# A change to a kernel

A Trainium2 kernel in raw Bass. Each change is traced through the code before it is run; then its result is given, and at the end why.

## The inputs

From the reference program:

~~~python
kernel_name = 'mk_gnn_preln_d4_gnn_r8_113cc4'
~~~

The reference program's inputs, by name, type and shape:

~~~text
x: float32 [12500, 64]
src: int32 [400000]
dst: int32 [400000]
edge_weight: float32 [400000]
L0_gnn_W1: float32 [128, 64]
L0_gnn_b1: float32 [64]
L0_gnn_W2: float32 [64, 64]
L0_gnn_b2: float32 [64]
L1_gnn_W: float32 [64, 64]
L1_gnn_b: float32 [64]
L2_gnn_W1: float32 [128, 64]
L2_gnn_b1: float32 [64]
L2_gnn_W2: float32 [128, 64]
L2_gnn_b2: float32 [64]
L3_gnn_W_self: float32 [64, 64]
L3_gnn_b_self: float32 [64]
L3_gnn_W_neigh: float32 [64, 64]
L3_gnn_b_neigh: float32 [64]
~~~

## The kernel

This version passes the check below.

~~~python
import concourse.bass as bass
from concourse import mybir
from contextlib import ExitStack
N, E, D = 12500, 400000, 64
P = 128
TILES = -(-N // P)
ROWS = P * TILES
LANE = E // P
K = 25
R = 5
BLOCKS = LANE // K
ITERS = BLOCKS // R
HG = 5
HBUF = 5
CHUNK = 25
PIVOTS = LANE // CHUNK
NT = 7
NGROUPS = TILES // NT
ACC_SETS, ACC_PER_SET = 2, 5
FULL = 3.4028234663852886e38
LAST_ROWS = N - (P - 1) * TILES
BEYOND = 2.0 * E
def build(nc, x, src, dst, edge_weight, l0_w1, l0_b1, l0_w2, l0_b2, l1_w, l1_b,
          l2_w1, l2_b1, l2_w2, l2_b2, l3_ws, l3_bs, l3_wn, l3_bn, out):
    f32, bf16, i32 = mybir.dt.float32, mybir.dt.bfloat16, mybir.dt.int32
    ALU, ACT, AX = mybir.AluOpType, mybir.ActivationFunctionType, mybir.AxisListType
    assert N <= ROWS and E == P * LANE and LANE == K * R * ITERS and BLOCKS == R * ITERS
    ctx = ExitStack()
    with ctx:
        def sb(name, shape, dt=f32):
            return ctx.enter_context(nc.sbuf_tensor(name, shape, dt))
        def ps(name, shape):
            return ctx.enter_context(nc.psum_tensor(name, shape, f32))
        sems = {}
        def sem(name):
            if name not in sems:
                sems[name] = ctx.enter_context(nc.semaphore(name))
            return sems[name]
        def dram(name, shape, dt=f32):
            return nc.dram_tensor(name, shape, dt).ap()
        tab_edge_a = dram("tab_edge_a", (ROWS, D))
        tab_edge_b = dram("tab_edge_b", (ROWS, D))
        tab_gcn = dram("tab_gcn", (ROWS, D))
        tab_hop1 = dram("tab_hop1", (ROWS, D))
        tab_hop2 = dram("tab_hop2", (ROWS, D))
        tab_last = dram("tab_last", (ROWS, D))
        edge_rows = dram("edge_rows", (E, D))
        first_rows = dram("first_rows", (E, D))
        accs = [dram(f"acc{k}", (ROWS + P, D)) for k in range(ACC_SETS * ACC_PER_SET)]
        X = sb("X", [P, TILES, D])
        HM = sb("HM", [P, TILES, 2 * D])
        H, M = HM[:, :, 0:D], HM[:, :, D:2 * D]
        dst_f = sb("dst_f", [P, LANE])
        limit = dst_f
        keep = sb("keep", [P, LANE])
        ring = sb("ring", [P, R, K, D])
        fill = sb("fill", [P, R, K, D])
        idx = sb("idx", [P, R, K], i32)
        idx2 = sb("idx2", [P, R, K], i32)
        wblk = sb("wblk", [P, R, K])
        mblk = sb("mblk", [P, 2, K])
        srcf = sb("srcf", [P, K])
        dupc = sb("dupc", [P, K])
        dup1 = sb("dup1", [P, K])
        dup2 = sb("dup2", [P, K])
        dupjunk = sb("dupjunk", [P, 2, 4, P], bf16)
        hT = sb("hT", [P, 2, 512])
        eqw = sb("eqw", [P, 2, 4, P])
        oh_q = sb("oh_q", [P, HBUF, HG, P], bf16)
        oh_r = sb("oh_r", [P, HBUF, HG, TILES], bf16)
        hq, hr, ht = (sb(n, [P, PIVOTS]) for n in ("hq", "hr", "ht"))
        hi = sb("hi", [P, PIVOTS], i32)
        pivot = sb("pivot", [P, PIVOTS])
        ident = sb("ident", [P, P])
        before = sb("before", [P, P])
        earlier = sb("earlier", [P, P])
        iota_i = sb("iota_i", [P, P], i32)
        iota_b = sb("iota_b", [P, P], bf16)
        colp_i = sb("colp_i", [P, 2], i32)
        lane0 = sb("lane0", [P, 1])
        spare = sb("spare", [P, 1])
        ones = sb("ones", [P, TILES])
        w_ab = sb("w_ab", [D, 2 * D])
        w_diag = sb("w_diag", [P, P])
        w_gcn = sb("w_gcn", [D, D])
        w_hop1 = sb("w_hop1", [P, D])
        w_hop2 = sb("w_hop2", [P, D])
        node_f = sb("node_f", [P, TILES + 1])
        node_i = sb("node_i", [P, TILES + 1], i32)
        chunk_f = sb("chunk_f", [P, TILES + 1])
        chunk_i = sb("chunk_i", [P, TILES + 1], i32)
        edge0 = sb("edge0", [P, TILES + 1])
        w_lastT = sb("w_lastT", [D, 2 * D])
        w_last = sb("w_last", [P, D])
        bias = {n: sb("bias_" + n, [P, D]) for n in ("e1", "e2", "gcn", "hop1", "hop2", "last", "last2")}
        stat = {n: sb("stat_" + n, [P, TILES]) for n in
                ("mean", "var", "rstd", "deg", "has", "incl", "nsrc", "ndst", "inv", "tmp")}
        eps = sb("eps", [P, 1])
        start_i = sb("start_i", [P, TILES], i32)
        end_i = sb("end_i", [P, TILES], i32)
        fix_i = sb("fix_i", [P, 1], i32)
        first_i = sb("first_i", [P, 1], i32)
        prev_i = sb("prev_i", [P, 1], i32)
        col = {n: sb("col_" + n, [P, 1]) for n in
               ("first", "prev", "cnt", "cont", "whole", "k", "contL", "offs", "tot")}
        krow = sb("krow", [D, P])
        krowL = sb("krowL", [D, P])
        carryT = sb("carryT", [D, P + 1])
        tail = sb("tail", [P, D])
        fixrow = sb("fixrow", [P, D])
        zero_row = sb("zero_row", [P, D])
        lane_init = sb("lane_init", [P, D])
        tp = [ps(f"tp{k}", [P, 512]) for k in range(2)]
        om = [ps(f"om{k}", [P, 512]) for k in range(2)]
        hist = ps("hist", [P, TILES])
        pa = ps("pa", [P, P])
        pb = ps("pb", [P, P])
        chunks = ring[:, :, :, :].rearrange("p r k f -> p (r k) f")
        lanes = lambda a: a.rearrange("(p c) -> p c", p=P)
        lrows = lambda a: a.rearrange("(p c) f -> p c f", p=P)
        nrows = lambda a: a.rearrange("(p t) f -> p t f", p=P)
        src_l, dst_l, w_l = lanes(src), lanes(dst), lanes(edge_weight)
        flat = lambda a: a.rearrange("p a b -> p (a b)")
        brow = lambda b: b.rearrange("(a n) -> a n", a=1).partition_broadcast(P)
        def wait(e, name, n):
            if not (isinstance(n, int) and n <= 0):
                e.wait_ge(sem(name), n)
        def gate(e):
            e.sem_inc(sem("gate_" + e.engine.name), 1)
        def loop(e, body):
            body(0)
            with e.Fori(1, ITERS) as i:
                body(i)
        class Chain:
            def __init__(self, e, name):
                self.e, self.name, self.n = e, name, 0
            def __call__(self, ins):
                self.n += 1
                ins.then_inc(sem(self.name), 1)
                self.e.wait_ge(sem(self.name), self.n)
            def clear(self):
                self.e.sem_clear(sem(self.name))
                self.n = 0
        def bcast(ap2, n=D):
            return ap2.unsqueeze(2).broadcast_to([P, ap2.shape[1], n])
        def brow3(b, n):
            return b.unsqueeze(1).broadcast_to([P, n, D])
        SUB = [range(a, min(a + 4, NT)) for a in range(0, NT, 4)]
        assert len(SUB) % 2 == 0 and TILES == NT * NGROUPS
        MM = {n: k * NGROUPS * len(SUB) for k, n in enumerate(("ab", "gcn", "hop1", "hop2", "last"))}
        def batches(name, g):
            return [(MM[name] + g * len(SUB) + q, q % 2, [g * NT + t for t in ts]) for q, ts in enumerate(SUB)]
        def mm_tensor(e, name, g, c0, c1, rhs, m):
            kd = c1 - c0
            for n, u, ts in batches(name, g):
                wait(e, "mm_copied", n - 1)
                for k, t in enumerate(ts):
                    last = e.transpose(tp[u][0:kd, k * P:(k + 1) * P], HM[:, t, c0:c1], ident[:, :])
                last.then_inc(sem("mm_turned"), 1)
                wait(e, "mm_copied", n + 1)
                wait(e, "mm_taken", n - 1)
                for k, t in enumerate(ts):
                    last = e.matmul(om[u][:, k * m:(k + 1) * m], hT[0:kd, u, k * P:(k + 1) * P],
                                    rhs, start=True, stop=True)
                last.then_inc(sem("mm_done"), 1)
        def mm_scalar(e, name, g, kd):
            for n, u, ts in batches(name, g):
                wait(e, "mm_turned", n + 1)
                wait(e, "mm_done", n - 1)
                e.activation(hT[0:kd, u, 0:len(ts) * P], tp[u][0:kd, 0:len(ts) * P], ACT.Copy)\
                    .then_inc(sem("mm_copied"), 1)
        def mm_vector(e, name, g, m, take):
            for n, u, ts in batches(name, g):
                wait(e, "mm_done", n + 1)
                take(om[u][:, 0:len(ts) * m].rearrange("p (n m) -> p n m", n=len(ts)), ts[0], len(ts))\
                    .then_inc(sem("mm_taken"), 1)
            e.wait_ge(sem("mm_taken"), n + 1)
        def norm_vector(e, chain, l, g):
            ts = slice(g * NT, (g + 1) * NT)
            xs, h, m = X[:, ts, :], H[:, ts, :], M[:, ts, :]
            mean, var, rstd = (stat[n][:, ts] for n in ("mean", "var", "rstd"))
            chain(e.tensor_reduce(out=mean, in_=xs, op=ALU.add, axis=AX.X))
            chain(e.tensor_scalar(mean, mean, 1.0 / D, None, ALU.mult))
            chain(e.tensor_tensor(h, xs, bcast(mean), ALU.subtract))
            chain(e.tensor_tensor(m, h, h, ALU.mult))
            e.tensor_reduce(out=var, in_=m, op=ALU.add, axis=AX.X).then_inc(sem("var"), 1)
            e.wait_ge(sem("std"), l * NGROUPS + g + 1)
            chain(e.reciprocal(rstd, rstd))
            chain(e.scalar_tensor_tensor(out=h, in0=h, scalar=0.0, in1=bcast(rstd), op0=ALU.max, op1=ALU.mult))
        def norm_scalar(e, l, g):
            ts = slice(g * NT, (g + 1) * NT)
            e.wait_ge(sem("var"), l * NGROUPS + g + 1)
            e.activation(stat["rstd"][:, ts], stat["var"][:, ts], ACT.Sqrt, bias=eps[:, 0:1], scale=1.0 / D)\
                .then_inc(sem("std"), 1)
        def divide(e, chain, val, n):
            q, r, t, ti = hq[:, 0:n], hr[:, 0:n], ht[:, 0:n], hi[:, 0:n]
            chain(e.tensor_scalar(ti, val, 1.0 / TILES, None, ALU.mult))
            chain(e.tensor_copy(q, ti))
            chain(e.scalar_tensor_tensor(out=r, in0=q, scalar=-float(TILES), in1=val, op0=ALU.mult, op1=ALU.add))
            chain(e.tensor_scalar(t, r, 0.0, None, ALU.is_lt))
            chain(e.tensor_tensor(q, q, t, ALU.subtract))
            chain(e.scalar_tensor_tensor(out=r, in0=t, scalar=float(TILES), in1=r, op0=ALU.mult, op1=ALU.add))
            chain(e.tensor_scalar(t, r, float(TILES), None, ALU.is_ge))
            chain(e.tensor_tensor(q, q, t, ALU.add))
            chain(e.scalar_tensor_tensor(out=r, in0=t, scalar=-float(TILES), in1=r, op0=ALU.mult, op1=ALU.add))
        def onehots(e, name, base, groups):
            for g in range(groups):
                k = g % HBUF
                wait(e, name + "_used", base + g - HBUF + 1)
                for c in range(HG):
                    j = g * HG + c
                    e.tensor_scalar(oh_q[:, k, c, :], iota_b[:, :], hq[:, j:j + 1], None, ALU.is_equal)
                    last = e.tensor_scalar(oh_r[:, k, c, :], iota_b[:, 0:TILES], hr[:, j:j + 1], None, ALU.is_equal)
                last.then_inc(sem(name + "_made"), 1)
        def count_tensor(e, name, base, groups, first):
            for g in range(groups):
                k = g % HBUF
                wait(e, name + "_made", base + g + 1)
                for c in range(HG):
                    last = e.matmul(hist[:, :], oh_q[:, k, c, :], oh_r[:, k, c, :],
                                    start=first and g == 0 and c == 0, stop=c == HG - 1,
                                    skip_group_check=True)
                last.then_inc(sem(name + "_used"), 1)
        PGRP = PIVOTS // HG
        def gather_slot(e, l, i, r, table):
            wait(e, f"indexed{r}", i * 16 + (l * 16 * ITERS + 16))
            gate(e)
            for j in range(K):
                e.indirect_dma_start(out=ring[:, r, j, :], out_offset=None, in_=table[:, :],
                                     in_offset=bass.IndirectOffsetOnAxis(ap=idx[:, r, j:j + 1], axis=0))\
                    .then_inc(sem(f"gathered{l}_{r}"), 16)
        def pass_index(e, l, i, r):
            wait(e, f"gathered{l}_{r}", i * (16 * K))
            gate(e)
            wait(e, "scanned", l * BLOCKS if isinstance(i, int) else i * R + (l * BLOCKS + r - R + 2))
            gate(e)
            wait(e, f"stored{r}", i * 16 + l * 16 * ITERS)
            gate(e)
            e.dma_start(idx[:, r, :], src_l[:, bass.ds((i * R + r) * K, K)]).then_inc(sem(f"indexed{r}"), 16)
        def pass_store(e, l, i, r):
            wait(e, "scanned", i * R + (l * BLOCKS + r + 1))
            e.dma_start(lrows(edge_rows)[:, bass.ds((i * R + r) * K, K), :], ring[:, r, :, :])\
                .then_inc(sem(f"stored{r}"), 16)
        def load_masks(e, chain, i, r):
            chain(e.tensor_copy(mblk[:, 0, :], keep[:, bass.ds((i * R + r) * K, K)]))
        def scan_columns(e, chain, buf, b, r, mask, op0, op1, cols, other=None):
            for n, j in enumerate(cols):
                prev = buf[:, r, j - 1, :] if j else buf[:, (r - 1) % R, K - 1, :]
                if isinstance(b, int) and b + j == 0:
                    prev = zero_row[:, :]
                this = buf[:, r, j, :] if other is None else other[:, n * D:(n + 1) * D]
                chain(e.scalar_tensor_tensor(out=buf[:, r, j, :], in0=prev, scalar=mask[:, j:j + 1],
                                             in1=this, op0=op0, op1=op1))
        def sum_pass_vector(e, l):
            chain = Chain(e, "v_loop")
            def body(i):
                for r in range(R):
                    load_masks(e, chain, i, r)
                    wait(e, f"gathered{l}_{r}", i * (16 * K) + 16 * K)
                    scan_columns(e, chain, ring, i * R + r, r, mblk[:, 0, :], ALU.mult, ALU.add, range(K))
                    chain.clear()
                    e.sem_inc(sem("scanned"), 1)
            loop(e, body)
        def fix_tensor(e, l):
            e.wait_ge(sem("tailed"), l + 1)
            e.transpose(pa[0:D, 0:P], tail[:, :], ident[:, :]).then_inc(sem("tail_turned"), 1)
            e.wait_ge(sem("carried"), l + 1)
            e.transpose(pb[:, 0:D], carryT[:, 0:P], ident[0:D, 0:D]).then_inc(sem("carry_turned"), 1)
        def fix_vector(e, chain, l, op0, op1, row, colc):
            e.tensor_copy(tail[:, :], ring[:, R - 1, K - 1, :]).then_inc(sem("tailed"), 1)
            chain(e.memset(M, 0.0))
            e.sem_inc(sem("cleared"), 1)
            e.wait_ge(sem("tail_turned"), l + 1)
            e.tensor_tensor_scan(out=carryT[:, 1:P + 1], data0=row[:, :], data1=pa[0:D, 0:P], initial=0.0,
                                 op0=op0, op1=op1).then_inc(sem("carried"), 1)
            e.wait_ge(sem("carry_turned"), l + 1)
            e.wait_ge(sem("fix_read"), 16 * (l + 1))
            e.scalar_tensor_tensor(out=fixrow[:, :], in0=pb[:, 0:D], scalar=colc[:, 0:1], in1=fixrow[:, :],
                                   op0=op0, op1=op1).then_inc(sem("fix_made"), 1)
        def fix_gpsimd(e, l):
            for r in range(R):
                e.wait_ge(sem(f"stored{r}"), 16 * ITERS * (l + 1))
            e.indirect_dma_start(out=fixrow[:, :], out_offset=None, in_=edge_rows[:, :],
                                 in_offset=bass.IndirectOffsetOnAxis(ap=fix_i[:, 0:1], axis=0))\
                .then_inc(sem("fix_read"), 16)
            e.wait_ge(sem("fix_made"), l + 1)
            e.indirect_dma_start(out=edge_rows[:, :], out_offset=bass.IndirectOffsetOnAxis(ap=fix_i[:, 0:1], axis=0),
                                 in_=fixrow[:, :], in_offset=None).then_inc(sem("fix_written"), 16)
            e.wait_ge(sem("fix_written"), 16 * (l + 1))
            e.wait_ge(sem("cleared"), l + 1)
            for t in range(TILES):
                e.indirect_dma_start(out=M[:, t, :], out_offset=None, in_=edge_rows[:, :],
                                     in_offset=bass.IndirectOffsetOnAxis(ap=end_i[:, t:t + 1], axis=0),
                                     bounds_check=E - 1, oob_is_err=False).then_inc(sem(f"node_rows{t // NT}"), 16)
        def first_rows_gpsimd(e, k, table):
            for t in range(TILES):
                e.indirect_dma_start(out=first_rows[:, :],
                                     out_offset=bass.IndirectOffsetOnAxis(ap=start_i[:, t:t + 1], axis=0),
                                     in_=H[:, t, :], in_offset=None,
                                     bounds_check=E - 1, oob_is_err=False).then_inc(sem(f"placed{k}"), 16)
            e.indirect_dma_start(out=lane_init[:, :], out_offset=None, in_=table[:, :],
                                 in_offset=bass.IndirectOffsetOnAxis(ap=first_i[:, 0:1], axis=0))\
                .then_inc(sem(f"lane_read{k}"), 16)
        def lane_start_sync(e, k):
            e.wait_ge(sem(f"placed{k}"), 16 * TILES)
            e.wait_ge(sem(f"lane_read{k}"), 16)
            e.dma_start(lrows(first_rows)[:, 0, :], lane_init[:, :]).then_inc(sem(f"lane_placed{k}"), 16)
            e.wait_ge(sem(f"lane_placed{k}"), 16)
        def load_fill(e, l, i, r):
            if not isinstance(i, int):
                wait(e, f"filled{l}", i * R + (r - R + 2))
                gate(e)
            e.dma_start(fill[:, r, :, :], lrows(first_rows)[:, bass.ds((i * R + r) * K, K), :])\
                .then_inc(sem(f"first{l}_{r}"), 16)
        MAXQ = [list(range(a, min(a + 8, K))) for a in range(0, K, 8)]
        NQ = len(MAXQ)
        assert NQ % 2 == 0
        def pairs(cols):
            return [cols[a:a + 2] for a in range(0, len(cols), 2)]
        LASTQ = [list(range(a, min(a + 4, K))) for a in range(0, K, 4)]
        NL = len(LASTQ)
        def back(q):
            return next(m for m in range(1, NL + 1) if (q - m if q >= m else q - m + NL) % 2 == q % 2)
        GROUPS = R * K // ACC_PER_SET
        SET_GROUPS = [len(range(s, GROUPS, ACC_SETS)) for s in range(ACC_SETS)]
        def wait_slot_added(e, i, r):
            if not (isinstance(i, int) and i == 0):
                for s in range(ACC_SETS):
                    upto = len(range(s, (r + 1) * K // ACC_PER_SET, ACC_SETS))
                    wait(e, f"added{s}", i * (16 * ACC_PER_SET * SET_GROUPS[s])
                         - 16 * ACC_PER_SET * (SET_GROUPS[s] - upto))
        def acc_buf(g, k):
            t = (ring if g % 2 else fill)[:, :, :, :].rearrange("p r k f -> p (r k) f")
            return t[:, k * NT:(k + 1) * NT, :]
        block = ctx.enter_context(nc.Block())
        def store_table(e, l, table):
            for g in range(NGROUPS):
                ts = slice(g * NT, (g + 1) * NT)
                e.wait_ge(sem("table_made"), (l - 1) * NGROUPS + g + 1)
                e.dma_start(nrows(table)[:, ts, :], H[:, ts, :]).then_inc(sem(f"tab{l}"), 16)
        @block.sync
        def _(e):
            e.dma_start(keep[:, :].bitcast(i32), dst_l).then_inc(sem("dst_in"), 16)
            e.wait_ge(sem("const"), 1)
            e.dma_start(prev_i[1:P, :], dst_l[0:P - 1, LANE - 1:LANE], allow_slow_non_contiguous=True)\
                .then_inc(sem("dst_in"), 16)
            e.wait_ge(sem("x_padded"), 1)
            e.dma_start(X[0:P - 1, :, :], x[0:(P - 1) * TILES, :].rearrange("(p t) f -> p t f", t=TILES))\
                .then_inc(sem("x_in"), 16)
            e.dma_start(X[P - 1:P, 0:LAST_ROWS, :], x[(P - 1) * TILES:N, :].rearrange("(p t) f -> p t f", p=1))\
                .then_inc(sem("x_in"), 16)
            for tile, w in ((w_ab[:, 0:D], l0_w1[0:D, :]), (w_ab[:, D:2 * D], l0_w1[D:2 * D, :]),
                            (w_gcn[:, :], l1_w[:, :]), (w_hop1[:, :], l2_w1[:, :]), (w_hop2[:, :], l2_w2[:, :]),
                            (w_lastT[:, 0:D], l3_ws[:, :]), (w_lastT[:, D:2 * D], l3_wn[:, :]),
                            *((bias[n][:, :], brow(b)) for n, b in (
                                ("e1", l0_b1), ("e2", l0_b2), ("gcn", l1_b), ("hop1", l2_b1), ("hop2", l2_b2),
                                ("last", l3_bs), ("last2", l3_bn)))):
                e.dma_start(tile, w).then_inc(sem("w_in"), 16)
            e.wait_ge(sem("diag_clear"), 1)
            e.dma_start(w_diag[0:D, 0:D], l0_w2[:, :]).then_inc(sem("w_in"), 16)
            e.dma_start(w_diag[D:P, D:P], l0_w2[:, :]).then_inc(sem("w_in"), 16)
            for r in range(R):
                pass_index(e, 0, 0, r)
            for g in range(NGROUPS):
                ts = slice(g * NT, (g + 1) * NT)
                e.wait_ge(sem("ab_made"), g + 1)
                e.dma_start(nrows(tab_edge_b)[:, ts, :], M[:, ts, :]).then_inc(sem("tab0"), 16)
            e.dma_start(nrows(tab_edge_a), H).then_inc(sem("tab_a"), 16)
            lane_start_sync(e, 0)
            e.wait_ge(sem("acc_zeroed"), 16 * len(accs))
            for r in range(R):
                load_fill(e, 0, 0, r)
            with e.Fori(1, ITERS) as i:
                for r in range(R):
                    pass_index(e, 0, i, r)
                    load_fill(e, 0, i, r)
            for l, table in ((1, tab_gcn), (2, tab_hop1), (3, tab_hop2)):
                store_table(e, l, table)
                def body(i):
                    for r in range(R):
                        pass_index(e, l, i, r)
                loop(e, body)
            store_table(e, 4, tab_last)
            lane_start_sync(e, 1)
            def body4(i):
                for r in range(R):
                    wait(e, "messages", (i * R + (r - R + 1)) * NL)
                    gate(e)
                    load_fill(e, 4, i, r)
                    e.dma_start(idx[:, r, :], src_l[:, bass.ds((i * R + r) * K, K)]).then_inc(sem(f"first4_{r}"), 16)
                    e.dma_start(wblk[:, r, :], w_l[:, bass.ds((i * R + r) * K, K)]).then_inc(sem(f"first4_{r}"), 16)
            loop(e, body4)
            for s in range(ACC_SETS):
                e.wait_ge(sem(f"added{s}"), 16 * ACC_PER_SET * SET_GROUPS[s] * ITERS)
            for g in range(NGROUPS):
                ts = slice(g * NT, (g + 1) * NT)
                wait(e, "aggregated", 3 * NGROUPS + g - 1)
                for k, a in enumerate(accs):
                    e.dma_start(acc_buf(g, k), nrows(a[0:ROWS, :])[:, ts, :]).then_inc(sem(f"acc_in{g % 2}"), 16)
            e.wait_ge(sem("x_final"), 1)
            e.dma_start(out[0:(P - 1) * TILES, :].rearrange("(p t) f -> p t f", t=TILES), X[0:P - 1, :, :])\
                .then_inc(sem("x_out"), 16)
            e.dma_start(out[(P - 1) * TILES:N, :].rearrange("(p t) f -> p t f", p=1), X[P - 1:P, 0:LAST_ROWS, :])\
                .then_inc(sem("x_out"), 16)
            e.wait_ge(sem("x_out"), 32)
        @block.gpsimd
        def _(e):
            chain = Chain(e, "g_chain")
            chain(e.memset(ident[:, :], 0.0))
            chain(e.memset(before[:, :], 1.0))
            chain(e.memset(earlier[:, :], 1.0))
            chain(e.affine_select(out=ident[:, :], in_=ident[:, :], compare_op=ALU.not_equal, fill=1.0,
                                  base=0, pattern=[[-1, P]], channel_multiplier=1))
            chain(e.affine_select(out=before[:, :], in_=before[:, :], compare_op=ALU.is_gt, fill=0.0,
                                  base=0, pattern=[[1, P]], channel_multiplier=-1))
            chain(e.affine_select(out=earlier[:, :], in_=earlier[:, :], compare_op=ALU.is_gt, fill=0.0,
                                  base=0, pattern=[[-1, P]], channel_multiplier=1))
            chain(e.iota(iota_i[:, :], pattern=[[1, P]], base=0, channel_multiplier=0))
            chain(e.iota(colp_i[:, 0:1], pattern=[[0, 1]], base=0, channel_multiplier=LANE))
            chain(e.iota(colp_i[:, 1:2], pattern=[[0, 1]], base=ROWS, channel_multiplier=1))
            chain(e.memset(prev_i[:, :], -1))
            chain(e.iota(node_i[:, :], pattern=[[1, TILES + 1]], base=0, channel_multiplier=TILES))
            e.sem_inc(sem("const"), 1)
            e.wait_ge(sem("chunked"), 1)
            for t in range(TILES + 1):
                e.indirect_dma_start(out=chunks[:, t, 0:CHUNK].bitcast(i32), out_offset=None,
                                     in_=dst.rearrange("(c k) -> c k", k=CHUNK),
                                     in_offset=bass.IndirectOffsetOnAxis(ap=chunk_i[:, t:t + 1], axis=0))\
                    .then_inc(sem("chunks_in"), 16)
            e.wait_ge(sem("tab0"), 16 * NGROUPS)
            e.wait_ge(sem("placeable"), 1)
            for r in range(R):
                gather_slot(e, 0, 0, r, tab_edge_b)
            e.wait_ge(sem("tab_a"), 16)
            e.wait_ge(sem("zeroed"), 16 * (LANE // (R * K)))
            first_rows_gpsimd(e, 0, tab_edge_a)
            with e.Fori(1, ITERS) as i:
                for r in range(R):
                    gather_slot(e, 0, i, r, tab_edge_b)
            fix_gpsimd(e, 0)
            for l, table in ((1, tab_gcn), (2, tab_hop1), (3, tab_hop2)):
                e.wait_ge(sem(f"tab{l}"), 16 * NGROUPS)
                def body(i):
                    for r in range(R):
                        gather_slot(e, l, i, r, table)
                loop(e, body)
                fix_gpsimd(e, l)
            e.wait_ge(sem("tab4"), 16 * NGROUPS)
            first_rows_gpsimd(e, 1, tab_last)
            e.wait_ge(sem("acc_zeroed"), 16 * len(accs))
            def body4(i):
                for r in range(R):
                    wait(e, "messages", (i * R + r) * NL + NL)
                    wait(e, "targets", i * R + (r + 1))
                    gate(e)
                    for g in range(K // ACC_PER_SET):
                        G = r * (K // ACC_PER_SET) + g
                        s = G % ACC_SETS
                        n = i * SET_GROUPS[s] + G // ACC_SETS
                        if not (isinstance(n, int) and n == 0):
                            wait(e, f"added{s}", n * (16 * ACC_PER_SET))
                            gate(e)
                        for a in range(ACC_PER_SET):
                            j = g * ACC_PER_SET + a
                            e.indirect_dma_start(
                                out=accs[s * ACC_PER_SET + a][:, :],
                                out_offset=bass.IndirectOffsetOnAxis(ap=idx2[:, r, j:j + 1], axis=0),
                                in_=ring[:, r, j, :], in_offset=None, compute_op=ALU.add)\
                                .then_inc(sem(f"added{s}"), 16)
            loop(e, body4)
        @block.vector
        def _(e):
            chain = Chain(e, "v_chain")
            e.memset(fill[:, :, :, :], 0.0).then_inc(sem("fill_clear"), 1)
            e.memset(X[96:P, :, :], 0.0).then_inc(sem("x_padded"), 1)
            e.memset(w_diag[:, :], 0.0).then_inc(sem("diag_clear"), 1)
            chain(e.memset(zero_row[:, :], 0.0))
            e.wait_ge(sem("const"), 1)
            chain(e.tensor_copy(iota_b[:, :], iota_i[:, :]))
            chain(e.tensor_copy(lane0[:, :], colp_i[:, 0:1]))
            chain(e.tensor_copy(spare[:, :], colp_i[:, 1:2]))
            chain(e.memset(ones[:, :], 1.0))
            chain(e.memset(carryT[:, :], 0.0))
            chain(e.memset(eps[:, :], 1e-5))
            chain(e.tensor_copy(node_f[:, :], node_i[:, :]))
            def take_ab(p, t, n):
                e.tensor_tensor(H[:, t:t + n, :], p[:, :, 0:D], brow3(bias["e1"][:, :], n), ALU.add)
                return e.tensor_copy(M[:, t:t + n, :], p[:, :, D:2 * D])
            e.wait_ge(sem("dst_in"), 32)
            chain(e.tensor_copy(first_i[:, :], keep[:, 0:1].bitcast(i32)))
            chain(e.tensor_copy(dst_f[:, :], keep[:, :].bitcast(i32)))
            chain(e.tensor_copy(col["first"][:, :], first_i[:, :]))
            chain(e.tensor_copy(col["prev"][:, :], prev_i[:, :]))
            chain(e.tensor_tensor(keep[:, 1:LANE], dst_f[:, 1:LANE], dst_f[:, 0:LANE - 1], ALU.is_equal))
            chain(e.memset(keep[:, 0:1], 0.0))
            loop_chain = Chain(e, "v_loop")
            chain(e.tensor_copy(pivot[:, :], dst_f[:, 0:LANE:CHUNK]))
            divide(e, chain, pivot[:, :], PIVOTS)
            onehots(e, "hd", 0, PGRP)
            e.wait_ge(sem("hd_used"), PGRP)
            chain(e.tensor_scalar(oh_q[:, :, :, :].rearrange("p a b c -> p (a b c)")[:, 0:LANE], dst_f[:, :], col["first"][:, 0:1], 0.0, ALU.is_equal, ALU.add,
                                  accum_out=col["cnt"][:, :]))
            chain(e.tensor_scalar(limit[:, :], keep[:, :], 2.0, -1.0, ALU.mult, ALU.add))
            chain(e.tensor_scalar(limit[:, :], limit[:, :], FULL, None, ALU.mult))
            chain(e.scalar_tensor_tensor(out=fix_i[:, :], in0=col["cnt"][:, :], scalar=-1.0, in1=lane0[:, :],
                                         op0=ALU.add, op1=ALU.add))
            chain(e.tensor_tensor(col["cont"][:, :], col["first"][:, :], col["prev"][:, :], ALU.is_equal))
            chain(e.tensor_scalar(col["whole"][:, :], col["cnt"][:, :], float(LANE), None, ALU.is_equal))
            chain(e.tensor_tensor(col["k"][:, :], col["whole"][:, :], col["cont"][:, :], ALU.mult))
            chain(e.tensor_scalar(col["contL"][:, :], col["cont"][:, :], 2.0, -1.0, ALU.mult, ALU.add))
            chain(e.tensor_scalar(col["contL"][:, :], col["contL"][:, :], FULL, None, ALU.mult))
            chain(e.tensor_tensor_scan(out=stat["incl"][:, :], data0=ones[:, :], data1=hist[:, :],
                                       initial=0.0, op0=ALU.mult, op1=ALU.add))
            chain(e.tensor_copy(col["tot"][:, :], stat["incl"][:, TILES - 1:TILES]))
            e.sem_inc(sem("counted"), 1)
            e.wait_ge(sem("offset"), 1)
            chain(e.tensor_copy(col["offs"][:, :], pa[:, 0:1]))
            chain(e.tensor_copy(krow[:, :], pb[0:D, :]))
            chain(e.tensor_scalar(krowL[:, :], krow[:, :], 2.0, -1.0, ALU.mult, ALU.add))
            chain(e.tensor_scalar(krowL[:, :], krowL[:, :], FULL, None, ALU.mult))
            chain(e.tensor_copy(chunk_f[:, 0:1], col["offs"][:, :]))
            chain(e.tensor_scalar(chunk_f[:, 1:TILES + 1], stat["incl"][:, :], col["offs"][:, 0:1], None, ALU.add))
            chain(e.tensor_scalar(chunk_f[:, :], chunk_f[:, :], -1.0, 0.0, ALU.add, ALU.max))
            chain(e.tensor_copy(chunk_i[:, :], chunk_f[:, :]))
            e.sem_inc(sem("chunked"), 1)
            def place_nodes():
                e.wait_ge(sem("chunks_in"), 16 * (TILES + 1))
                mc = chunks[:, 0:TILES + 1, 0:CHUNK]
                chain(e.tensor_tensor(mc, mc.bitcast(i32), bcast(node_f[:, :], CHUNK), ALU.is_lt))
                chain(e.tensor_reduce(out=edge0[:, :], in_=mc, op=ALU.add, axis=AX.X))
                chain(e.scalar_tensor_tensor(out=edge0[:, :], in0=chunk_f[:, :], scalar=float(CHUNK), in1=edge0[:, :],
                                             op0=ALU.mult, op1=ALU.add))
                chain(e.tensor_tensor(stat["deg"][:, :], edge0[:, 1:TILES + 1], edge0[:, 0:TILES], ALU.subtract))
                chain(e.tensor_scalar(stat["has"][:, :], stat["deg"][:, :], 0.0, None, ALU.is_gt))
                chain(e.tensor_scalar(stat["tmp"][:, :], stat["has"][:, :], -BEYOND, BEYOND, ALU.mult, ALU.add))
                chain(e.tensor_tensor(start_i[:, :], stat["tmp"][:, :], edge0[:, 0:TILES], ALU.add))
                chain(e.scalar_tensor_tensor(out=end_i[:, :], in0=stat["tmp"][:, :], scalar=-1.0,
                                             in1=edge0[:, 1:TILES + 1], op0=ALU.add, op1=ALU.add))
                e.sem_inc(sem("placeable"), 1)
                chain(e.tensor_scalar(stat["deg"][:, :], stat["deg"][:, :], 1.0, None, ALU.max))
                chain(e.reciprocal(stat["inv"][:, :], stat["deg"][:, :]))
                e.sem_inc(sem("degrees"), 1)
            e.wait_ge(sem("w_in"), 16 * 16)
            chain(e.tensor_tensor(w_ab[:, 0:D], w_ab[:, 0:D], w_ab[:, D:2 * D], ALU.subtract))
            chain(e.tensor_tensor(bias["last"][:, :], bias["last"][:, :], bias["last2"][:, :], ALU.add))
            e.wait_ge(sem("x_in"), 32)
            for g in range(NGROUPS + 1):
                if g < NGROUPS:
                    norm_vector(e, chain, 0, g)
                    e.sem_inc(sem("normed"), 1)
                if g == NGROUPS - 2:
                    place_nodes()
                if g:
                    mm_vector(e, "ab", g - 1, 2 * D, take_ab)
                    e.sem_inc(sem("ab_made"), 1)
            def body0(i):
                for r in range(R):
                    b = i * R + r
                    load_masks(e, loop_chain, i, r)
                    loop_chain(e.tensor_copy(mblk[:, 1, :], limit[:, bass.ds(b * K, K)]))
                    wait(e, f"first0_{r}", i * 16 + 16)
                    scan_columns(e, loop_chain, fill, b, r, mblk[:, 0, :], ALU.mult, ALU.add, range(K))
                    e.sem_inc(sem("filled0"), 1)
                    wait(e, f"gathered0_{r}", i * (16 * K) + 16 * K)
                    loop_chain(e.tensor_tensor(ring[:, r, :, :], ring[:, r, :, :], fill[:, r, :, :], ALU.add))
                    e.sem_inc(sem("summed0"), 1)
                    loop_chain(e.tensor_copy(srcf[:, :], idx[:, r, :]))
                    divide(e, loop_chain, srcf[:, :], K)
                    onehots(e, "hs", b * (K // HG), K // HG)
                    for q, cols in enumerate(MAXQ):
                        wait(e, "products0", b * NQ + (q + 1))
                        scan_columns(e, loop_chain, ring, b, r, mblk[:, 1, :], ALU.min, ALU.max, cols, om[q % 2])
                        e.sem_inc(sem("taken0"), 1)
                    loop_chain.clear()
                    e.sem_inc(sem("scanned"), 1)
            loop(e, body0)
            fix_vector(e, chain, 0, ALU.min, ALU.max, krowL, col["contL"])
            e.wait_ge(sem("hs_used"), LANE // HG)
            chain(e.tensor_scalar(stat["nsrc"][:, :], hist[:, :], 1.0, None, ALU.max))
            e.sem_inc(sem("degrees"), 1)
            e.wait_ge(sem("rooted"), 2)
            chain(e.reciprocal(stat["nsrc"][:, :], stat["nsrc"][:, :]))
            chain(e.reciprocal(stat["ndst"][:, :], stat["ndst"][:, :]))
            for g in range(NGROUPS):
                ts = slice(g * NT, (g + 1) * NT)
                h, m, xs = H[:, ts, :], M[:, ts, :], X[:, ts, :]
                e.wait_ge(sem(f"node_rows{g}"), 16 * NT)
                chain(e.tensor_tensor(m, m, brow3(bias["e2"][:, :], NT), ALU.add))
                chain(e.tensor_tensor(h, m, m, ALU.subtract))
                chain(e.scalar_tensor_tensor(out=h.bitcast(i32), in0=h, scalar=0.0, in1=bcast(stat["has"][:, ts]),
                                             op0=ALU.is_equal, op1=ALU.mult))
                chain(e.tensor_tensor(m, m, xs, ALU.add))
                chain(e.copy_predicated(xs, h.bitcast(i32), m))
                norm_vector(e, chain, 1, g)
                chain(e.tensor_tensor(h, h, bcast(stat["nsrc"][:, ts]), ALU.mult))
                e.sem_inc(sem("table_made"), 1)
            sum_pass_vector(e, 1)
            def take_gcn(p, t, n):
                h, xs = H[:, t:t + n, :], X[:, t:t + n, :]
                chain(e.tensor_tensor(h, p, brow3(bias["gcn"][:, :], n), ALU.add))
                chain(e.scalar_tensor_tensor(out=h, in0=h, scalar=0.01, in1=h, op0=ALU.mult, op1=ALU.max))
                return e.tensor_tensor(xs, xs, h, ALU.add)
            def take_hop1(p, t, n):
                h = H[:, t:t + n, :]
                chain(e.tensor_tensor(h, p, brow3(bias["hop1"][:, :], n), ALU.add))
                return e.tensor_scalar(h, h, 0.0, None, ALU.max)
            def take_add(name):
                def take(p, t, n):
                    h, xs = H[:, t:t + n, :], X[:, t:t + n, :]
                    chain(e.tensor_tensor(h, p, brow3(bias[name][:, :], n), ALU.add))
                    return e.tensor_tensor(xs, xs, h, ALU.add)
                return take
            def nodes(l, name, factor, take, norm):
                fix_vector(e, chain, l, ALU.mult, ALU.add, krow, col["cont"])
                for g in range(NGROUPS + 1):
                    if g < NGROUPS:
                        ts = slice(g * NT, (g + 1) * NT)
                        e.wait_ge(sem(f"node_rows{g}"), 16 * NT * (l + 1))
                        chain(e.tensor_tensor(M[:, ts, :], M[:, ts, :], bcast(stat[factor][:, ts]), ALU.mult))
                        e.sem_inc(sem("aggregated"), 1)
                    if g:
                        mm_vector(e, name, g - 1, D, take)
                        if norm is not None:
                            norm_vector(e, chain, norm, g - 1)
                        e.sem_inc(sem("table_made"), 1)
            nodes(1, "gcn", "ndst", take_gcn, 2)
            sum_pass_vector(e, 2)
            nodes(2, "hop1", "inv", take_hop1, None)
            sum_pass_vector(e, 3)
            nodes(3, "hop2", "inv", take_add("hop2"), 3)
            e.wait_ge(sem("w_turned"), 1)
            chain(e.tensor_copy(w_last[:, :], pa[:, 0:D]))
            e.sem_inc(sem("w_copied"), 1)
            def body4(i):
                for r in range(R):
                    b = i * R + r
                    load_masks(e, loop_chain, i, r)
                    wait(e, f"first4_{r}", i * 48 + 48)
                    loop_chain(e.tensor_copy(srcf[:, :], idx[:, r, :]))
                    e.sem_inc(sem("numbered"), 1)
                    scan_columns(e, loop_chain, fill, b, r, mblk[:, 0, :], ALU.mult, ALU.add, range(K))
                    e.sem_inc(sem("filled4"), 1)
                    for q, cols in enumerate(LASTQ):
                        g = b * NL + q
                        wait(e, "spread", g + 1)
                        wait(e, "products4", b * NL + (q + 1 - back(q)))
                        wait(e, "matched", b * NL + (q + 1 - back(q)))
                        for k, j in enumerate(cols):
                            row = tp[q % 2][:, k * P:(k + 1) * P]
                            e.tensor_scalar(eqw[:, q % 2, k, :], row, srcf[:, j:j + 1], wblk[:, r, j:j + 1],
                                            ALU.is_equal, ALU.mult)
                            last = e.scalar_tensor_tensor(out=dupjunk[:, q % 2, k, :], in0=row, scalar=srcf[:, j:j + 1],
                                                          in1=earlier[:, :], op0=ALU.is_equal, op1=ALU.mult,
                                                          accum_out=dupc[:, j:j + 1])
                        last.then_inc(sem("matched"), 1)
                    wait(e, "matched", b * NL + NL)
                    loop_chain(e.tensor_scalar(dup1[:, :], dupc[:, :], 0.0, None, ALU.is_gt))
                    loop_chain(e.tensor_scalar(dup2[:, :], srcf[:, :], -1.0, spare[:, 0:1], ALU.mult, ALU.add))
                    loop_chain(e.tensor_tensor(dup2[:, :], dup2[:, :], dup1[:, :], ALU.mult))
                    wait_slot_added(e, i, r)
                    loop_chain(e.tensor_tensor(idx2[:, r, :], dup2[:, :], srcf[:, :], ALU.add))
                    loop_chain.clear()
                    e.sem_inc(sem("targets"), 1)
            loop(e, body4)
            for g in range(NGROUPS + 1):
                if g < NGROUPS:
                    m = M[:, g * NT:(g + 1) * NT, :]
                    e.wait_ge(sem(f"acc_in{g % 2}"), 16 * len(accs) * (g // 2 + 1))
                    chain(e.tensor_tensor(m, acc_buf(g, 0), acc_buf(g, 1), ALU.add))
                    for k in range(2, len(accs)):
                        chain(e.tensor_tensor(m, m, acc_buf(g, k), ALU.add))
                    e.sem_inc(sem("aggregated"), 1)
                if g:
                    mm_vector(e, "last", g - 1, D, take_add("last"))
            e.sem_inc(sem("x_final"), 1)
        @block.scalar
        def _(e):
            zero = fill[:, :, :, :].rearrange("p r k f -> p (r k) f")
            firsts = iter(range(0, LANE, R * K))
            def zero_part(c):
                e.dma_start(lrows(first_rows)[:, c:c + R * K, :], zero).then_inc(sem("zeroed"), 16)
            e.wait_ge(sem("fill_clear"), 1)
            for g in range(NGROUPS + 1):
                if g < NGROUPS:
                    norm_scalar(e, 0, g)
                    if g % 2:
                        zero_part(next(firsts))
                if g:
                    mm_scalar(e, "ab", g - 1, D)
            for c in firsts:
                zero_part(c)
            for a in accs:
                e.dma_start(a.rearrange("(p t) f -> p t f", p=P), zero[:, 0:TILES + 1, :])\
                    .then_inc(sem("acc_zeroed"), 16)
            e.wait_ge(sem("degrees"), 1)
            e.activation(stat["ndst"][:, :], stat["deg"][:, :], ACT.Sqrt).then_inc(sem("rooted"), 1)
            def body0(i):
                for r in range(R):
                    b = i * R + r
                    wait(e, "summed0", b + 1)
                    e.activation(ring[:, r, :, :], ring[:, r, :, :], ACT.Relu).then_inc(sem("relued0"), 1)
                    for q, cols in enumerate(MAXQ):
                        rows, w = (P, len(cols) // 2 * P) if len(cols) > 1 else (D, P)
                        wait(e, "turned0", b * NQ + (q + 1))
                        wait(e, "products0", b * NQ + (q - 1))
                        e.activation(hT[0:rows, q % 2, 0:w], tp[q % 2][0:rows, 0:w], ACT.Copy)\
                            .then_inc(sem("copied0"), 1)
                    pass_store(e, 0, i, r)
            loop(e, body0)
            e.wait_ge(sem("degrees"), 2)
            e.activation(stat["nsrc"][:, :], stat["nsrc"][:, :], ACT.Sqrt).then_inc(sem("rooted"), 1)
            for g in range(NGROUPS):
                norm_scalar(e, 1, g)
            for l, name, kd, norm in ((1, "gcn", D, 2), (2, "hop1", 2 * D, None), (3, "hop2", 2 * D, 3)):
                def body(i):
                    for r in range(R):
                        pass_store(e, l, i, r)
                loop(e, body)
                for g in range(NGROUPS):
                    mm_scalar(e, name, g, kd)
                    if norm is not None:
                        norm_scalar(e, norm, g)
            def body4(i):
                for r in range(R):
                    b = i * R + r
                    wait_slot_added(e, i, r)
                    for q, cols in enumerate(LASTQ):
                        wait(e, "products4", b * NL + (q + 1))
                        e.activation(ring[:, r, cols[0]:cols[-1] + 1, :],
                                     om[q % 2][:, 0:len(cols) * D].rearrange("p (k f) -> p k f", f=D), ACT.Copy)\
                            .then_inc(sem("messages"), 1)
            loop(e, body4)
            for g in range(NGROUPS):
                mm_scalar(e, "last", g, 2 * D)
        @block.tensor
        def _(e):
            e.wait_ge(sem("const"), 1)
            count_tensor(e, "hd", 0, PGRP, True)
            e.wait_ge(sem("counted"), 1)
            e.matmul(pa[:, 0:1], before[:, :], col["tot"][:, :], start=True, stop=True)
            e.matmul(pb[0:D, :], col["k"][:, 0:1].broadcast_to([P, D]), ident[:, :], start=True, stop=True)\
                .then_inc(sem("offset"), 1)
            for g in range(NGROUPS):
                e.wait_ge(sem("normed"), g + 1)
                mm_tensor(e, "ab", g, 0, D, w_ab[:, :], 2 * D)
            e.wait_ge(sem("placeable"), 1)
            def body0(i):
                for r in range(R):
                    b = i * R + r
                    wait(e, "relued0", b + 1)
                    for q, cols in enumerate(MAXQ):
                        wait(e, "copied0", b * NQ + (q - 1))
                        gate(e)
                        for k, c in enumerate(pairs(cols)):
                            m = len(c) * D
                            last = e.transpose(tp[q % 2][0:m, k * P:(k + 1) * P],
                                               ring[:, r, c[0]:c[-1] + 1, :], ident[:, :])
                        last.then_inc(sem("turned0"), 1)
                        wait(e, "copied0", b * NQ + (q + 1))
                        wait(e, "taken0", b * NQ + (q - 1))
                        for k, c in enumerate(pairs(cols)):
                            m = len(c) * D
                            last = e.matmul(om[q % 2][:, k * P:k * P + m], hT[0:m, q % 2, k * P:(k + 1) * P],
                                            w_diag[0:m, 0:m], start=True, stop=True)
                        last.then_inc(sem("products0"), 1)
                    count_tensor(e, "hs", b * (K // HG), K // HG, isinstance(i, int) and r == 0)
            loop(e, body0)
            fix_tensor(e, 0)
            for l, name, c0, rhs in ((1, "gcn", D, w_gcn), (2, "hop1", 0, w_hop1), (3, "hop2", 0, w_hop2)):
                fix_tensor(e, l)
                for g in range(NGROUPS):
                    e.wait_ge(sem("aggregated"), (l - 1) * NGROUPS + g + 1)
                    mm_tensor(e, name, g, c0, 2 * D, rhs[:, :], D)
            e.transpose(pa[:, 0:D], w_lastT[:, :], ident[0:D, 0:D]).then_inc(sem("w_turned"), 1)
            def spread(b, q, cols):
                wait(e, "matched", b * NL + (q + 1 - back(q)))
                for k, j in enumerate(cols):
                    last = e.matmul(tp[q % 2][:, k * P:(k + 1) * P], srcf[:, j:j + 1].broadcast_to([P, P]),
                                    ident[:, :], start=True, stop=True)
                last.then_inc(sem("spread"), 1)
            def body4(i):
                for r in range(R):
                    b = i * R + r
                    wait(e, "numbered", b + 1)
                    spread(b, 0, LASTQ[0])
                    for q, cols in enumerate(LASTQ):
                        if q + 1 < NL:
                            spread(b, q + 1, LASTQ[q + 1])
                        if q == 0:
                            wait(e, "filled4", b + 1)
                        wait(e, "matched", b * NL + (q + 1))
                        wait(e, "messages", b * NL + (q + 1 - back(q)))
                        for k, j in enumerate(cols):
                            last = e.matmul(om[q % 2][:, k * D:(k + 1) * D], eqw[:, q % 2, k, :],
                                            fill[:, r, j, :], start=True, stop=True)
                        last.then_inc(sem("products4"), 1)
            loop(e, body4)
            e.wait_ge(sem("w_copied"), 1)
            for g in range(NGROUPS):
                e.wait_ge(sem("aggregated"), 3 * NGROUPS + g + 1)
                mm_tensor(e, "last", g, 0, 2 * D, w_last[:, :], D)
_INS = ["x", "src", "dst", "edge_weight", "L0_gnn_W1", "L0_gnn_b1", "L0_gnn_W2", "L0_gnn_b2", "L1_gnn_W",
        "L1_gnn_b", "L2_gnn_W1", "L2_gnn_b1", "L2_gnn_W2", "L2_gnn_b2", "L3_gnn_W_self", "L3_gnn_b_self",
        "L3_gnn_W_neigh", "L3_gnn_b_neigh"]
def kernel(**inputs):
    import numpy as _np
    import concourse.bacc as _bacc
    from concourse import mybir as _mybir
    from concourse.bass_utils import run_bass_kernel_spmd as _run
    nc = _bacc.Bacc("TRN2", target_bir_lowering=False, num_devices=1)
    arrays, args = {}, []
    for name in _INS:
        a = _np.ascontiguousarray(inputs[name])
        arrays["in_" + name] = a
        args.append(nc.dram_tensor("in_" + name, a.shape, _mybir.dt.from_np(a.dtype), kind="ExternalInput").ap())
    args.append(nc.dram_tensor("out_0", (N, D), _mybir.dt.float32, kind="ExternalOutput").ap())
    build(nc, *args)
    return _run(nc, [arrays], core_ids=[0]).results[0]["out_0"]
~~~

## The check

Each version is built for the chip and then run in the instruction-level simulator with its race detector on. The run must end, and the outputs must be finite and agree with the reference within bounds. A version can fail by a data race, a semaphore race, a deadlock, NaN or inf, wrong values, a read of memory that it has not written, or a refusal by the build. The simulator fills memory that was never written with NaN and refuses most reads of bytes that still belong to an earlier tile.

## Change 1, to the kernel above

~~~diff
--- before.py
+++ after.py
@@ -253,6 +253,12 @@
                                              in1=this, op0=op0, op1=op1))
         def sum_pass_vector(e, l):
             chain = Chain(e, "v_loop")
+            chain(e.memset(M, 0.0))
+            if l == 2:
+                chain(e.memset(fill[:, :, :, :], 0.0))
+                e.sem_inc(sem("fill_clear"), 1)
+            chain.clear()
+            e.sem_inc(sem("cleared"), 1)
             def body(i):
                 for r in range(R):
                     load_masks(e, chain, i, r)
@@ -268,8 +274,6 @@
             e.transpose(pb[:, 0:D], carryT[:, 0:P], ident[0:D, 0:D]).then_inc(sem("carry_turned"), 1)
         def fix_vector(e, chain, l, op0, op1, row, colc):
             e.tensor_copy(tail[:, :], ring[:, R - 1, K - 1, :]).then_inc(sem("tailed"), 1)
-            chain(e.memset(M, 0.0))
-            e.sem_inc(sem("cleared"), 1)
             e.wait_ge(sem("tail_turned"), l + 1)
             e.tensor_tensor_scan(out=carryT[:, 1:P + 1], data0=row[:, :], data1=pa[0:D, 0:P], initial=0.0,
                                  op0=op0, op1=op1).then_inc(sem("carried"), 1)
@@ -367,7 +371,6 @@
                 e.dma_start(nrows(tab_edge_b)[:, ts, :], M[:, ts, :]).then_inc(sem("tab0"), 16)
             e.dma_start(nrows(tab_edge_a), H).then_inc(sem("tab_a"), 16)
             lane_start_sync(e, 0)
-            e.wait_ge(sem("acc_zeroed"), 16 * len(accs))
             for r in range(R):
                 load_fill(e, 0, 0, r)
             with e.Fori(1, ITERS) as i:
@@ -380,6 +383,13 @@
                     for r in range(R):
                         pass_index(e, l, i, r)
                 loop(e, body)
+                if l == 2:
+                    e.wait_ge(sem("fill_clear"), 2)
+                    for a in accs:
+                        e.dma_start(a.rearrange("(p t) f -> p t f", p=P),
+                                    fill[:, :, :, :].rearrange("p r k f -> p (r k) f")[:, 0:TILES + 1, :])\
+                            .then_inc(sem("acc_zeroed"), 16)
+            e.wait_ge(sem("acc_zeroed"), 16 * len(accs))
             store_table(e, 4, tab_last)
             lane_start_sync(e, 1)
             def body4(i):
@@ -573,6 +583,8 @@
                         e.sem_inc(sem("taken0"), 1)
                     loop_chain.clear()
                     e.sem_inc(sem("scanned"), 1)
+            chain(e.memset(M, 0.0))
+            e.sem_inc(sem("cleared"), 1)
             loop(e, body0)
             fix_vector(e, chain, 0, ALU.min, ALU.max, krowL, col["contL"])
             e.wait_ge(sem("hs_used"), LANE // HG)
@@ -680,18 +692,19 @@
             def zero_part(c):
                 e.dma_start(lrows(first_rows)[:, c:c + R * K, :], zero).then_inc(sem("zeroed"), 16)
             e.wait_ge(sem("fill_clear"), 1)
+            e.wait_ge(sem("x_in"), 32)
+            for _ in range(4):
+                zero_part(next(firsts))
             for g in range(NGROUPS + 1):
                 if g < NGROUPS:
                     norm_scalar(e, 0, g)
-                    if g % 2:
+                    if g < NGROUPS - 2:
                         zero_part(next(firsts))
                 if g:
                     mm_scalar(e, "ab", g - 1, D)
+            e.wait_ge(sem("tab0"), 16 * NGROUPS)
             for c in firsts:
                 zero_part(c)
-            for a in accs:
-                e.dma_start(a.rearrange("(p t) f -> p t f", p=P), zero[:, 0:TILES + 1, :])\
-                    .then_inc(sem("acc_zeroed"), 16)
             e.wait_ge(sem("degrees"), 1)
             e.activation(stat["ndst"][:, :], stat["deg"][:, :], ACT.Sqrt).then_inc(sem("rooted"), 1)
             def body0(i):
~~~

### Trace

1. Diff by hunk.
 - `sum_pass_vector` (l = 1, 2, 3): zeroes M first on `v_loop`; for l = 2 also zeroes `fill` and raises `fill_clear`; clears `v_loop`; raises `cleared`.
 - `fix_vector`: loses the memset of M and the `cleared` increment.
 - sync, layer 0: loses the `acc_zeroed` wait before `load_fill(e, 0, 0, r)`.
 - sync, layers 1 to 3: after the l = 2 loop, waits `fill_clear` 2 and zeroes the ten accs from `fill`; waits `acc_zeroed` before `store_table(e, 4, tab_last)`.
 - vector: `chain(e.memset(M, 0.0))` and `cleared` now stand just before `loop(e, body0)`.
 - scalar: waits `x_in` 32, spreads the `zero_part` calls differently, waits `tab0`, and no longer zeroes the accs.

2. Counts in the scalar hunk. LANE = 3125 and R*K = 125, so `firsts` has 25 entries. NGROUPS = 98/7 = 14. Four parts go out first, then g = 0..11 gives 12, and 9 remain for the last loop. The total is 25, and gpsimd waits `zeroed` 16*25 = 400. It closes; `next` never runs out.

3. Can the scalar waits hang? `x_in` reaches 32 by two sync DMAs that need `x_padded` from vector, which needs nothing of scalar. `tab0` 224 needs `ab_made` 14 from vector, which needs `std` 14 and `mm_done`, both fed by scalar before the `tab0` wait. Before its tab0 stores sync runs `pass_index(e, 0, 0, r)`, whose waits are zero or skipped for i = 0. No cycle arises.

4. `acc_zeroed` wait removed in layer 0. Did it also protect `fill`? Old acc DMAs read `fill`; they are gone there. The remaining early readers are the 25 zero parts. gpsimd waits `zeroed` 400, then `first_rows_gpsimd` raises `placed0`, and `lane_start_sync(e, 0)` waits `placed0` 16*98 before `load_fill`. So the overwrite of `fill` is ordered.

5. `fill` zeroed at l = 2. Previous users: body0 on vector, and the `first0_r` loads, each waited by body0. The vector memset follows in the same engine after many chained waits. Sync waits `fill_clear` >= 2; the first increment belongs to the opening memset, the second follows `chain(e.memset(fill...))`. The next writer is `load_fill(e, 4, ...)`, after `acc_zeroed` 160 and in sync program order. gpsimd also waits `acc_zeroed` 160 before accumulating. Nothing touches `fill` in l = 2 or 3, since the sum passes use `ring`. The source slice is 99 of 125 rows, and the acc has 12544 + 128 = 128*99 rows. This fits.

6. `v_loop` use. body0 ends each slot with `loop_chain.clear()`, so the semaphore is 0. The new chain counts 1 (or 2 for l = 2), waits for each, clears, sets n = 0, and body(i) starts from 0. Same engine, in order. Closed.

7. M zeroed at the head of l = 1, 2, 3. Before l = 1, M was read by vector only, with `var` answered through `std`. Before l = 2, the "gcn" transposes read `HM[:, t, D:2D]`; `mm_vector` waited `mm_done`, which follows `mm_copied` and therefore the transposes. l = 3 repeats that with hop1. The table stores read H, not M. gpsimd's `node_rows` writes come after `cleared` l+1, and `cleared` now reaches 1, 2, 3, 4 in vector order. Can `cleared` 2 arrive while layer 0 is gathering M? Vector waits every `node_rows{g}` before `sum_pass_vector(e, 1)`, so no.

8. M zeroed for layer 0. Who reads M just before? `take_ab` writes M with `e.tensor_copy(M[:, t:t + n, :], ...)`. Vector then does `e.sem_inc(sem("ab_made"), 1)`, and sync does `e.wait_ge(sem("ab_made"), g + 1)` followed by `e.dma_start(nrows(tab_edge_b)[:, ts, :], M[:, ts, :]).then_inc(sem("tab0"), 16)`. These DMAs read M from SBUF.
 Last trip, g = 14: `mm_vector(e, "ab", 13, ...)`, `ab_made` becomes 14, the for loop ends, body0 is only defined, and the next vector instruction is `chain(e.memset(M, 0.0))`, covering all 98 columns.
 Does vector wait for `tab0` anywhere before it? The waits on `tab0` are gpsimd's and the new scalar one, `e.wait_ge(sem("tab0"), 16 * NGROUPS)`. Vector's preceding waits are `mm_done`, `mm_taken`, `std`, `w_in`, `x_in` and, in `place_nodes`, `chunks_in`; none follows a tab0 store of group 13.
 In the old place the memset followed body0, whose `gathered0_r` waits come from gathers issued after gpsimd's `tab0` wait. That path is now after the memset.

9. Could scalar's `tab0` wait pass to vector indirectly? After it scalar issues zero parts and raises `rooted`, and vector waits `rooted` only after body0. Scalar's last `mm_copied` and `std` precede the wait. So no path carries it back.

10. Size of the exposure: group 13's store cannot start until sync sees `ab_made` 14, the same moment vector is free to start the memset. The Trainium skill's DMA page puts the landing of a DMA behind its completion semaphore, with a fixed cost near 2 µs, so the memset of 98*64 elements per partition overlaps it. The store reads M while zeros are written, with nothing ordering the two; tab_edge_b can also take zero rows.

11. Other places: the `x_in` wait in scalar only delays. `cleared` for layer 0 is raised once, and gpsimd waits 1. No operand rule is touched: memset on strided M stood in the old code on the same engine.

12. Forecast: the vector memset of M against the tab_edge_b DMA reads is unordered on every schedule, and the detector should meet it in layer 0, before any output compare. Zeroed messages giving wrong values would come second. Everything else closes.

Verdict before the run: it fails with a data race (chance of passing: 4 in 100).

### Result

The version failed with a data race.

~~~text
RaceCondition: Single-core race (core 0)
WRITE(HM) without proper synchronization with prior op READ(HM) that updates tab0 to 16, but this WRITE only waited on tab0 >= 0. The prior op is SDMA packets on HWDGE queue of SP (qSPDynamicHW) engines 0,1,2,3,4,5,6,7,8,9,10,11,12,13,14,15 (#25 on engine 0).
Prior Instruction I-96 :  SP DMACopy wait:S[ab_made]>=1 out=[dt.float32@tab_edge_b_set:[[6272, 128], [64, 7], [1, 64]]] in=[dt.float32@HM_set+64:[[12544, 128], [128, 7], [1, 64]]] queue=qSPDynamicHW mode=Copy oob_is_err=True cce_op=AluOpType.bypass single_packet=False ant_dge_precooked=True  update:S[tab0]+=16
Current Instruction I-8039 : DVE Memset out=[dt.float32@HM_set+64:[[12544, 128], [128, 98], [1, 64]]] mode=Const constant=0  update:S[v_chain]++1
~~~

## Trying a fix

Step 8 of the trace found it: I-8039, the memset of M before body0, waits for no `tab0` count, while I-96, the first group's `tab_edge_b` store, still reads HM at +64. All 14 stores are exposed, so the repair makes vector itself wait for 16 * 14 = 224.

~~~diff
--- before.py
+++ after.py
@@ -584,4 +584,5 @@
                     loop_chain.clear()
                     e.sem_inc(sem("scanned"), 1)
+            e.wait_ge(sem("tab0"), 16 * NGROUPS)
             chain(e.memset(M, 0.0))
             e.sem_inc(sem("cleared"), 1)
~~~

Each store adds 16, so 224 means that all fourteen have read M before the memset begins. Vector has already raised `ab_made` to 14, and sync needs nothing later from vector, so no deadlock follows. The later memsets of M run beside table stores of H in the same HM rows; those columns are disjoint. The deferred zeroing of the accumulators is the other untested part, but its counts of 2 and 160 close. Chance of passing: 86 in 100.

The patched version passed the check.

The run confirms that one wait for 224 suffices in the simulator; the patched version was not run on a chip. It cures the fault and keeps the clear ahead of body0, now ordered after the stores. The cause's "still reads HM" overstates: the message shows missing order, not overlap in time. The try's "sync needs nothing later from vector" holds for these stores only: the later `pass_index` and `load_fill` calls wait for `scanned` and `filled0`. Its "the other untested part" counts too few: beside the later clears, which it names, and the accumulators, the `load_fill` calls that lost their `acc_zeroed` wait were new too. No hunk was run alone.

## Why change 1 failed

A write over bytes that a DMA reads must be ordered after those reads. A wait for the DMA's full completion increment gives that order, directly or through another engine's wait: the message names the missing `tab0` wait, and the Trainium skill's DMA page says that only the full count shows a DMA to be done. In the passing kernel the memset stood in `fix_vector`, after body0, whose `gathered0_r` waits follow gathers that gpsimd issues only after its own `tab0` wait.

A chip can be harmed: the late stores, group 13's above all, could carry zeros into `tab_edge_b` (not run).

The trace in hindsight. The forecast was right, by the true cause. Step 8 decided it; step 9 closed the indirect path, and step 10 sized the exposure. Step 10 followed group 13's store; the message reports group 0's, part of the same missing wait. Step 10's "the landing of a DMA behind its completion semaphore" has the order reversed: the increment follows the landing. The missing order that it reports is real.

Step 5 is false in "Nothing touches `fill` in l = 2 or 3": the l = 2 memset writes it and ten acc DMAs then read it; the order given there still holds. Step 8's list of vector's "preceding waits" omits `v_chain`, `const`, `dst_in`, `hd_used` and `offset`; none follows a `tab0` store, so the finding stands.

The zero rows named second cannot arise in the patched version, which waits for the stores.

To carry over. When a write is moved earlier, list the DMAs that may still read its bytes and check that the new place is ordered after those reads, for example by the engine's own wait on their completion or through another engine's wait, because the code that it used to follow may have supplied that order indirectly.
